# A change to a kernel

A Trainium2 kernel in raw Bass. Each change is traced through the code before it is run; then its result is given, and at the end why.

## The inputs

From the reference program:

~~~python
kernel_name = 'mk_cond_seq_d1_seqx_r2_a3c5b6'
~~~

The reference program's inputs, by name, type and shape:

~~~text
x: float32 [2, 2048, 576]
cond_1152: float32 [2, 576]
L0_cond_w_mod: float32 [576, 3456]
L0_cond_b_mod: float32 [3456]
L0_cond_w_qkv: float32 [576, 1728]
L0_cond_b_qkv: float32 [1728]
L0_cond_g_q: float32 [36]
L0_cond_g_k: float32 [36]
L0_cond_w_proj: float32 [576, 576]
L0_cond_b_proj: float32 [576]
L0_cond_w1: float32 [576, 2304]
L0_cond_b1: float32 [2304]
L0_cond_w2: float32 [2304, 576]
L0_cond_b2: float32 [576]
~~~

## The kernel

This version passes the check below. Parts that the changes do not touch are left out, as marked.

~~~python
import concourse.bass as bass
import numpy as np
from concourse import mybir
from collections import namedtuple
from contextlib import ExitStack
F32 = mybir.dt.float32
F32R = mybir.dt.float32r
F16 = mybir.dt.float16
BF16 = mybir.dt.bfloat16
I32 = mybir.dt.int32
ALU = mybir.AluOpType
ACT = mybir.ActivationFunctionType
AX = mybir.AxisListType
B, N, H = 2, 2048, 576
NH = 16
HD = H // NH
MLP = 4 * H
EPS = 1e-6
P = 128
KF = H // P
KT = H - KF * P
KC = KF + 1
CH = 512
TPC = CH // P
NCH = N // CH
NT = N // P
GH = 4
NG = NH // GH
GW = GH * HD
QK = 2 * GH
# ... lines 31 to 35 left out
SP = 112
FT = MLP // P
HALF = H // 2
WS = 64.0
STEPS = NT // 2
UNITS = GH * NCH
# ... lines 42 to 46 left out
def bcast(ap, axis, n):
    v = ap.unsqueeze(axis)
    shape = list(v.shape)
    shape[axis] = n
    return v.broadcast_to(shape)
class Start:
    AHEAD = 2
    SLICED = KC + 1
    COLS = 3 * GW
    def __init__(self, nc, ctx, keep, place, ps, wq, xhi, x, c, w_mod, b_mod, w_qkv, b_qkv, g_q, g_k, b2, gates_dram):
        sb = lambda n, s, d, at: place("st_" + n, s, d, at)
        sem = lambda n: ctx.enter_context(nc.semaphore("st_" + n))
        self.nc, self.keep, self.ps, self.wq = nc, keep, ps, wq
        self.c, self.w_mod, self.b_mod, self.w_qkv, self.b_qkv = c, w_mod, b_mod, w_qkv, b_qkv
        self.g_q, self.g_k, self.b2, self.gates_dram = g_q, g_k, b2, gates_dram
# ... lines 62 to 65 left out
        self.rows = (sb("rows_first", [P, KC * P], F32, 103168), sb("rows_rest", [P, KC * P], F32, 207104))
# ... lines 67 to 69 left out
        self.cT, self.eT, self.rT = (sb(n, [P, KC, B], F32, 157568 + 64 * i) for i, n in enumerate(("cT", "eT", "rT")))
        self.gain2 = sb("gain2", [P, 2, HD], F32, 157760)
        self.bound = sb("bound", [P, 2], F32, 158080)
# ... lines 73 to 79 stand in the diff
        self.lone_mean = sb("lone_mean", [P, 8], F32, 211072)
        self.c_loaded, self.small_loaded, self.b2_loaded = sem("c_loaded"), sem("small_loaded"), sem("b2_loaded")
        self.zeroed, self.exp_ready, self.silu_step, self.silu_ready = sem("zeroed"), sem("silu_exp"), sem("silu_step"), sem("silu_ready")
        self.gain_step, self.ident_zero, self.ident_done = sem("gain_step"), sem("ident_zero"), sem("ident_done")
# ... lines 84 to 89 stand in the diff
        self.w_loaded, self.w_sum, self.w_mean, self.w_centred, self.w_high, self.w_low = (
            sem("w_" + n) for n in ("loaded", "sum", "mean", "centred", "high", "low"))
    def load_c(self, sp):
        with self.nc.allow_non_contiguous_dma(reason="two short vectors"):
            for b in range(B):
                sp.dma_start(self.cT[:, 0:KF, b], self.c[b, 0:KF * P].rearrange("(k p) -> p k", p=P)).then_inc(self.c_loaded, 16)
                sp.dma_start(self.cT[0:KT, KF, b:b + 1], self.c[b, KF * P:H].rearrange("(p k) -> p k", k=1)).then_inc(self.c_loaded, 16)
    def load_first(self, sp):
# ... lines 98 to 100 left out
        sp.dma_start(wm[0:KT, KF, :], w[KF * P:H, :]).then_inc(self.wm_loaded[0][1], 16)
        sp.dma_start(wm[KT:KT + 1, KF, :], self.b_mod[0:2 * H].unsqueeze(0)).then_inc(self.wm_loaded[0][1], 16)
    def load_rest(self, sp):
        w = self.w_mod[:, 2 * H:6 * H]
        sp.wait_ge(self.rows_ready, 1)
        sp.dma_start(self.wm_low[:, :, :], w[0:3 * P, :].rearrange("(k p) n -> p k n", p=P)).then_inc(self.wm_loaded[1][0], 16)
        sp.dma_start(self.wm_mid[:, :], w[3 * P:4 * P, :]).then_inc(self.wm_loaded[1][1], 16)
# ... lines 108 to 113 stand in the diff
    def store_gates(self, sp):
        sp.wait_ge(self.gates_ready, 2)
        rows = self.gates_dram.rearrange("(b v n) -> b v n", b=B, v=3)
        for v, q, part in ((0, 0, 0), (1, 96, 0), (2, 96, 1)):
            for b in range(B):
                sp.dma_start(rows[b:b + 1, v, :], self.gate_rows[q + 16 * b:q + 16 * b + 1, part, :]).then_inc(self.gates_stored, 16)
    def of_group(self, ap, g):
        return ap.rearrange("p (t n) -> p t n", t=3)[:, :, g * GW:(g + 1) * GW]
    def load_group(self, sp, g):
        st = self.stage[g].rearrange("p k (t n) -> p k t n", t=3)
        for t in range(3):
            cols = slice(t * H + g * GW, t * H + (g + 1) * GW)
            sp.dma_start(st[:, 0:KF, t, :], self.w_qkv[0:KF * P, cols].rearrange("(k p) n -> p k n", p=P)).then_inc(self.landed[g], 16)
        tail, bias = self.of_group(self.w_qkv[KF * P:H, :], g), self.of_group(bcast(self.b_qkv, 0, KT), g)
        for p0, k, src in ((0, KF, tail), (KT, KF, tail), (0, KC, tail), (KT, KC, bias)):
            sp.dma_start(st[p0:p0 + KT, k, :, :], src).then_inc(self.landed[g], 16)
    def load_words(self, sp, n):
        g = self.AHEAD + n
        tail, bias = self.of_group(self.w_qkv[KF * P:H, :], g), self.of_group(bcast(self.b_qkv, 0, KT), g)
        part = lambda i, p0, p1: self.word[n][i][p0:p1, :].rearrange("p (t n) -> p t n", t=3)
        for k in range(KF):
            sp.dma_start(part(k, 0, P), self.of_group(self.w_qkv[k * P:(k + 1) * P, :], g)).then_inc(self.w_loaded, 16)
        for p0, i, src in ((0, KF, tail), (KT, KF, tail), (0, KC, tail), (KT, KC, bias)):
            sp.dma_start(part(i, p0, p0 + KT), src).then_inc(self.w_loaded, 16)
# ... lines 138 to 152 left out
        nc, keep, gain2, bound = self.nc, self.keep, self.gain2, self.bound
# ... lines 154 to 163 left out
    def rows_of(self, pe, s):
# ... lines 165 to 167 left out
        for k in range(KC):
# ... lines 169 to 172 left out
            rows = P if k < KF else KT + 1
# ... lines 174 to 178 left out
    def take_rows(self, act, s):
        n, rows = 32 * (2, 4)[s], self.rows[s]
# ... lines 181 to 190 left out
    def take_cols(self, act, s):
        act.wait_ge(self.turned, s + 1)
        vecs, cols = (2, 4)[s], self.keep.cols
        many = lambda ap, ks: ap.rearrange("p (k q b r) -> p q b k r", k=ks, q=vecs, b=B)[:, :, :, :, 0]
        parts = (((self.ps[:, 6, 0:64 * KC], 0, KC),), ((self.ps[:, 6, :], 0, KF), (self.ps[:, 7, 0:P], KF, KC)))[s]
        for v, add in ((0, 0.0), (1, 1.0)):
# ... lines 197 to 207 left out
    def centre(self, dve, g):
        nc, mean = self.nc, self.mean[g]
        whole = self.stage[g][:, :, 0:2 * GW].rearrange("p k (e d) -> p k e d", d=HD)
# ... lines 211 to 215 left out
    def cut_high(self, act, g):
        st, cols = self.stage[g], self.group_cols(g)
# ... lines 218 to 228 left out
    def cut_low(self, dve, g):
        st, cols, wq = self.stage[g], self.group_cols(g), self.wq
# ... lines 231 to 234 left out
    def slice_at(self, G, u, late=0):
# ... lines 236 to 247 left out
    def high_word(self, act, n, i):
        cols, word, wq = self.group_cols(self.AHEAD + n), self.word[n][i], self.wq
# ... lines 250 to 260 left out
    def low_word(self, dve, n, i):
        cols, word, wq = self.group_cols(self.AHEAD + n), self.word[n][i], self.wq
# ... lines 263 to 270 left out
def split_products(xhi, xlo, w, tokens, cols, bias=True):
    for k in range(KF):
        yield xhi[:, k, tokens], w[:, k, cols]
        yield xhi[:, k, tokens], w[:, KF + k, cols]
        yield xlo[:, k, tokens], w[:, k, cols]
    yield xhi[:, KF, tokens], w[:, 8, cols]
    if bias:
# ... lines 278 to 291 stand in the diff
        xhi = sb("xhi", [P, KC, N], F16, 34560)
        xlo = sb("xlo", [P, KC, N], F16, 55040)
        qk_even = sb("qk_even", [P, QK, N], F16, 75520)
        v32 = sb("v32", [P, 2 * NT, GH, HD], F32, 108288)
        qk_odd = sb("qk_odd", [P, QK, N], F16, 126720)
        stk = sb("stk", [P, 2, TPC, QK, P], F16, 126720)
# ... lines 298 to 303 left out
        aff = sb("aff", [P, 2, CH], F32, 188160)
# ... lines 305 to 309 left out
        xy = sb("xy", [P, KC * P], F32, 207104)
        nmv = sb("nmv", [P, NT, 2], F32, 209664)
        nrstd = sb("nrstd", [P, 2, NT], F32, 209792)
        tssq = sb("tssq", [P, 2, QK], F32, 209920)
        diag = sb("diag", [P, P], F16, 209984)
        nmax = sb("nmax", [P, 1], F32, 210240)
        mv = sb("mv", [P, TPC, 2], F32, 210272)
        rstd = sb("rstd", [P, 2, TPC], F32, 210304)
        ssq = sb("ssq", [P, 2, 2, TPC * QK], F32, 210336)
        stats = sb("stats", [P, TPC, 2, 6], F32, 210848)
        nstats = stats[:, 0, :, :]
        pgate = keep.gate[:, 16:20]
        qkT = (qk_even, qk_odd)
# ... lines 323 to 329 stand in the diff
        xt_ready, aff_ready, xhi_ready, xlo_ready = sem("xt"), sem("aff"), sem("xhi"), sem("xlo")
        qkv_ready, raw_ready = sem("qkv"), sem("raw")
        sq_ready, ssq_ready, msq_ready, hrstd_ready = sem("sq"), sem("ssq"), sem("msq"), sem("hrstd")
        yn_ready, yg_ready, high_ready, low_ready = sem("yn"), sem("yg"), sem("high"), sem("low")
        tq_stored = [sem("tq_stored0"), sem("tq_stored1")]
        scores_ready, exp_done, plo_ready, pv_done = sem("scores"), sem("exp"), sem("plo"), sem("pv")
# ... lines 336 to 343 stand in the diff
        word = xy[:, 0:H].rearrange("p (a n) -> p a n", a=2)
        word_hi, word_lo = wq[:, 0:2, 0:HALF], wq[:, 2:4, 0:HALF]
# ... lines 346 to 357 stand in the diff
            def load_x(t):
                if t >= 2:
                    sp.wait_ge(y_ready, t - 1)
                sp.dma_start(xin[:, (t % 2) * TPC:(t % 2 + 1) * TPC, :],
                             xf[t * CH:(t + 1) * CH, :].rearrange("(i p) n -> p i n", p=P)).then_inc(x_loaded[t % 2], 16)
# ... lines 363 to 372 left out
            start.load_first(sp)
            load_x(1)
            start.load_group(sp, 1)
# ... lines 376 to 383 stand in the diff
            sp.wait_ge(n_mv, 1)
            sp.dma_start(xy[:, 0:H], xf[N:N + P, :]).then_inc(n_loaded, 16)
# ... lines 386 to 388 left out
            for stored in tq_stored:
                sp.wait_ge(stored, 16 * TPC * NCH // 2)
            start.load_words(sp, 0)
            def store_sums(G, u):
                U = G * UNITS + u
                C, h = (G // NG) * NCH + u % NCH, (G % NG) * GH + u // NCH
                sp.wait_ge(oT_ready, U + 1 + OT)
                sp.wait_ge(oT_stored, OS * (U + OT))
                for part, p0 in ((0, 0), (1, RW)):
                    sp.dma_start(sums_dram[part, bass.ds(C, 1), bass.ds(h * HD, HD), :].rearrange("c d t -> (c d) t"),
                                 oT[p0:p0 + HD, :]).then_inc(oT_stored, 16)
                sp.dma_start(den_dram[bass.ds(C, 1), bass.ds(h, 1), :].rearrange("c h t -> (c h) t"),
                             oT[HD:RW, :]).then_inc(oT_stored, 16)
            def unit(G, u):
                U = G * UNITS + u
# ... lines 404 to 419 stand in the diff
                    if i == 0:
                        sp.wait_ge(n_lo, NT + 1)
                    else:
                        sp.wait_ge(w_low, i)
                    sp.dma_start(xy[0:src.shape[0], 0:H], src).then_inc(w_loaded, 16)
                if G == 1 and u == 0:
                    sp.wait_ge(scores_ready, UNITS * STEPS)
                    sp.wait_ge(start.w_loaded, 16 * 8)
                    start.load_words(sp, 1)
# ... lines 429 to 434 stand in the diff
                    store_sums((U - 1) // UNITS, (U - 1) % UNITS)
                if 0 <= i < SLICES:
                    src, half, r0, cols = slices[i]
                    n = src.shape[0]
                    sp.wait_ge(w_low, i + 1)
                    for h, part in enumerate((word_hi, word_lo)):
                        sp.dma_start(half[h, r0:r0 + n, cols].rearrange("p (a n) -> p a n", a=2), part[0:n]).then_inc(w_stored, 16)
                if G == GROUPS - 1:
# ... lines 443 to 451 stand in the diff
            store_sums(GROUPS - 1, UNITS - 1)
            sp.wait_ge(oT_stored, OS * (GROUPS * UNITS + OT))
            rest.sync(sp)
        @block.gpsimd
        def _(pool):
            gate = lambda n: pool.tensor_tensor(pgate[:, n:n + 1], keep.eps[:, 0:1], keep.eps[:, 0:1], ALU.add)
            def head(Hh):
                part, h = (Hh // GH) % 2, Hh % GH
                v = v32[:, part * NT:(part + 1) * NT, h, :]
                pool.wait_ge(pv_done, max(Hh - 1, 0) * NCH * STEPS + 1)
# ... lines 462 to 466 left out
                pool.tensor_tensor(v16[:, Hh % 2, :, RW:VW], v, v16[:, Hh % 2, :, 0:HD], ALU.subtract).then_inc(head_ready, 1)
# ... lines 468 to 486 left out
            def power(m):
                t, i0, i1 = PARTS[m]
                cols = slice(i0 * QK, i1 * QK)
# ... lines 490 to 506 left out
            for k in range(KC):
                pool.wait_ge(aff_ready, k + 1)
                pool.tensor_copy(xhi[:, k, 0:CH], aff[:, k % 2, :]).then_inc(xhi_ready, 1)
# ... lines 510 to 520 left out
            power(1)
            head_of(0, 0, NT // 2)
            power(2)
            tile_power(0)
            power(3)
            power(4)
# ... lines 527 to 544 stand in the diff
                    start.centre_word(pool, *start.slice_at(G, u))
                if G == GROUPS - 1:
                    rest.gpsimd_early(pool, u)
# ... lines 548 to 551 left out
        def _(act):
            def tile_high(X):
                act.wait_ge(t_yg, X + 1)
                act.wait_ge(t_stored, 16 * X + 16)
                act.copy(tstk[:, :, 1:1 + HD], txc[:, :, :]).then_inc(t_high, 1)
            def tile_high_again():
                act.copy(tstk[:, 0:GH, 1 + 2 * HD:SW], txc[:, 0:GH, :])
                act.copy(tstk[:, GH:QK, 1 + HD:1 + 2 * HD], txc[:, GH:QK, :]).then_inc(t_high, 1)
            def tile_v(X, row):
                act.wait_ge(t_mm, X + 1)
                act.activation(v32[:, bass.ds(row, 1), :, :].rearrange("p a h d -> p (a h d)"), tile_bank[:, 2 * GW:3 * GW],
                               ACT.Copy, scale=1.0 / WS)
            def tile_square(X):
                act.wait_ge(t_low, X + 1)
                act.wait_ge(t_high, 2 * X + 1)
                act.activation(txc[:, :, :].rearrange("p e d -> p (e d)"), tile_bank[:, 0:2 * GW], ACT.Square).then_inc(t_sq, 1)
            def keep_oT(U):
# ... lines 569 to 588 stand in the diff
                X = U + 1
                tail, fresh = G < GROUPS - 1, G < GROUPS - 2 or (G == GROUPS - 2 and not at_end)
                row = (G % 2) * NT if at_end else ((G + 1) % 2) * NT + u + 1
                for s in range(STEPS):
                    n = U * STEPS + s
                    if s == LAG and not first:
                        keep_oT(U)
                    act.wait_ge(scores_ready, n + 1)
                    if not first or s >= NP:
                        act.wait_ge(pv_done, n + 1 - NP + 1)
                    elif s == 0:
                        act.wait_ge(start.gates_stored, 16 * 3 * B)
                    act.activation(p[:, s % NP, :], ps[:, 2 * (s % 2):2 * (s % 2) + 2, :].rearrange("p a n -> p (a n)"),
                                   ACT.Exp).then_inc(exp_done, 1)
                    if tail and s == 0:
                        tile_high(U)
                    if tail and s == 1:
                        tile_high_again()
                    if fresh and s == 2:
# ... lines 608 to 618 stand in the diff
                        start.high_word(act, *start.slice_at(G, u, 1))
                    if G == GROUPS - 1:
                        rest.scalar_early(act, u, s)
            def affine(t, k):
# ... lines 623 to 628 left out
                act.activation(aff[:, n % 2, :], ps[:, 4 + n % 2, :], ACT.Identity,
                               bias=keep.cols[:, 0, 0, k:k + 1], scale=keep.cols[:, 0, 1, k:k + 1]).then_inc(aff_ready, 1)
                if t:
                    act.wait_ge(aff_ready, n + 1)
                    act.copy(xhi[:, k, t * CH:(t + 1) * CH], aff[:, n % 2, :]).then_inc(xhi_ready, 1)
            def raw(t, hh):
# ... lines 635 to 639 left out
                act.activation(v32[:, t * TPC + 2 * hh:t * TPC + 2 * hh + 2, :, :].rearrange("p i h d -> p i (h d)"),
                               ps[:, 2 * hh:2 * hh + 2, 2 * GW:3 * GW], ACT.Copy, scale=1.0 / WS).then_inc(raw_ready, 1)
# ... lines 642 to 647 left out
            def high(m):
# ... lines 649 to 654 left out
                part, heads = stk[:, t % 2, i0:i1, :, :], xc[:, t % 2, i0:i1, :, :]
# ... lines 656 to 707 left out
            for G in range(GROUPS):
                if G == 0:
                    unit(0, 0)
                sliced = min(max(SLICES - (G - SLICED) * UNITS, 0), UNITS) if G >= SLICED else 0
                if G == GROUPS - 1:
                    for u in range(UNITS - 1):
                        unit(G, u)
                elif G < 2:
                    for u in range(0 if G else 1, start.SLICED + 2):
# ... lines 717 to 722 stand in the diff
                else:
                    with act.Fori(0, sliced) as u:
                        unit(G, u, True)
                    with act.Fori(sliced, UNITS - 1) as u:
                        unit(G, u)
# ... lines 728 to 731 left out
        def _(dve):
            def tile_sum(X):
                dve.wait_ge(t_sq, X + 1)
                nc.vector.tensor_reduce(tssq[:, 0, :], txc[:, :, :], AX.X, ALU.add).then_inc(t_ssq, 1)
            def tile_normal(X):
                dve.wait_ge(t_rstd, X + 1)
                nc.vector.scalar_tensor_tensor(out=txc[:, :, :], in0=tile_bank[:, 0:2 * GW].rearrange("p (e d) -> p e d", e=QK), scalar=HD ** 0.5,
                                               in1=bcast(tssq[:, 1, :], 2, HD), op0=ALU.mult, op1=ALU.mult).then_inc(t_yn, 1)
                dve.wait_ge(t_yn, X + 2)
                nc.vector.tensor_tensor(txc[:, 0:GH, :], txc[:, 0:GH, :], bcast(keep.gain[:, :], 1, GH), ALU.mult).then_inc(t_yg, 1)
            def tile_low(X):
                dve.wait_ge(t_high, 2 * X + 2)
                for e, at in ((0, 1 + HD), (GH, 1 + 2 * HD)):
                    last = nc.vector.tensor_tensor(tstk[:, e:e + GH, at:at + HD], txc[:, e:e + GH, :], tstk[:, e:e + GH, 1:1 + HD], ALU.subtract)
                last.then_inc(t_low, 1)
# ... lines 747 to 754 stand in the diff
                for s in range(STEPS):
                    n = U * STEPS + s
                    dve.wait_ge(exp_done, n + 3)
                    high = p[:, s % NP, :].bitcast(BF16).rearrange("p (n t) -> p n t", t=2)[:, :, 1]
                    nc.vector.tensor_tensor(plo[:, s % NP, :], p[:, s % NP, :], high, ALU.subtract).then_inc(plo_ready, 1)
                    if tail and s == 1:
                        tile_low(U)
                    if s == 4 and start.slice_at(G, u):
                        start.sum_word(dve, *start.slice_at(G, u))
                    if s == 5 and start.slice_at(G, u, 1):
                        start.low_word(dve, *start.slice_at(G, u, 1))
                    if fresh and s == 3:
                        tile_sum(X)
                    if fresh and s == 6:
                        tile_normal(X)
                    if G == STATS_IN and s == 4:
                        dve.wait_ge(n_loaded, 16 * u + 16)
                        for h in range(2):
                            last = nc.vector.bn_stats(nstats[:, h, :], xy[:, h * HALF:(h + 1) * HALF])
                        last.then_inc(n_stats, 1)
# ... lines 775 to 785 stand in the diff
                        rest.vector_early(dve, u, s)
            nc.vector.memset(start.cT[KT:P, KF, :], 0.0).then_inc(start.zeroed, 1)
            nc.vector.memset(wq[KT:P, 9, :], 0.0).then_inc(start.blank, 1)
            nc.vector.memset(xlo[KT:P, KF, :], 1.0)
            nc.vector.memset(tstk[:, 0:GH, 0:1], 0.0)
# ... lines 791 to 799 stand in the diff
                dve.wait_ge(x_loaded[t % 2], 16 * (t // 2 + 1))
                if t:
                    dve.wait_ge(mv_ready, t)
                    dve.wait_ge(y_ready, t)
                nc.vector.memset(keep.gate[:, 23:24], 0.0)
# ... lines 805 to 822 left out
            def low_x(t, k):
                n, rows = t * KC + k, P if k < KF else KT
# ... lines 825 to 840 left out
            def low(m):
                t, i0, i1 = PARTS[m]
                part = stk[:, t % 2, i0:i1, :, :]
# ... lines 844 to 899 left out
            for G in range(GROUPS):
                with dve.If(dve_unsafe > 0):
                    with dve.Fori(0, GH * NT) as n:
                        g, h, i = G * GH * NT + n, n // NT, n % NT
                        dve.wait_ge(g_scores, g + 1)
                        nc.vector.tensor_reduce(nmax[:, 0:1], ps[:, 0:NCH, :].rearrange("p a n -> p (a n)"), AX.X, ALU.max,
                                                negate=True).then_inc(g_max, 1)
                        dve.wait_ge(g_max, g + 2)
# ... lines 908 to 917 stand in the diff
                    for u in range(start.SLICED + 2):
                        unit(G, u)
                    with dve.Fori(start.SLICED + 2, UNITS - 1) as u:
                        unit(G, u)
                elif sliced in (0, UNITS):
# ... lines 923 to 932 left out
        def _(pe):
            def scores(G, U, h, qc, s):
                pe.wait_ge(exp_done, U * STEPS + s + 1)
# ... lines 936 to 939 left out
                last.then_inc(scores_ready, 1)
            def sums(U, h, s):
                pe.wait_ge(plo_ready, U * STEPS + s + 1)
# ... lines 943 to 951 left out
                last.then_inc(pv_done, 1)
            def tile_products(X, t, G, some):
                ops = list(split_products(xhi, xlo, wq, bass.ds(t * P, P), slice(None)))
                g = G % NG
                if some.start == 0:
                    if isinstance(t, int) and t == 0 and G in (1, 2, 3):
# ... lines 958 to 977 stand in the diff
                    if k == 0:
                        pe.wait_ge(y_ready, t + 1)
# ... lines 980 to 1032 left out
            def attend(G, h, qc):
# ... lines 1034 to 1038 left out
                for s in range(STEPS):
# ... lines 1040 to 1044 left out
                    if fixed and u == 0 and G and s == 0:
                        pe.wait_ge(t_stored, 16 * G * NT + 16)
# ... lines 1047 to 1049 left out
                    elif s == LAG and fixed:
                        pe.wait_ge(head_ready, G * GH + h)
                    if s == LAG:
                        pe.wait_ge(oT_ready, U - 1 + OT)
                    if s >= LAG:
                        sums(U, h, s - LAG)
                    elif not first:
                        sums(U - 1, (h - 1) % GH if fixed and qc == 0 else h, s - LAG + STEPS)
                    if fresh and s < 2:
# ... lines 1059 to 1068 stand in the diff
                        g, h, i = G * GH * NT + n, n // NT, n % NT
                        if G == 0:
                            pe.wait_ge(raw_ready, 2 * NCH)
                            for stored in tq_stored:
# ... lines 1073 to 1080 stand in the diff
                            last = nc.tensor.matmul(ps[:, c, :], qkT[G % 2][0:RW, bass.ds(h, 1), bass.ds(i * P, P)].rearrange("p a n -> p (a n)"),
                                                    qkT[G % 2][0:RW, bass.ds(GH + h, 1), c * CH:(c + 1) * CH].rearrange("p a n -> p (a n)"),
# ... lines 1083 to 1089 stand in the diff
                    for u in range(UNITS):
                        attend(G, u // NCH, u % NCH)
                    continue
# ... lines 1093 to 1100 left out
def head_rows(k):
    f, end = k * P, min((k + 1) * P, H)
    while f < end:
        h, d = f // HD, f % HD
        heads = (end - f) // HD if d == 0 else 0
        width = heads * HD if heads else min(HD - d, end - f)
# ... lines 1107 to 1113 stand in the diff
    CHUNKS = B * NCH
    DW = NH * N // P
    SLICES = KC + 1 + KC * (MLP // H) + FT
# ... lines 1117 to 1124 left out
    def __init__(self, nc, ctx, keep, place, ps, ends, x, sums_dram, den_dram, rden_dram, out, halves, b1, gates_dram):
        sb = lambda n, s, d, at: place("ml_" + n, s, d, at)
        sem = lambda n: ctx.enter_context(nc.semaphore("ml_" + n))
        self.nc, self.keep, self.ps, self.ends = nc, keep, ps, ends
        self.xf = x.rearrange("b n h -> (b n) h")
        self.outf = out.rearrange("b n h -> (b n) h")
        self.sums_dram, self.den_dram, self.rden_dram, self.gates_dram = sums_dram, den_dram, rden_dram, gates_dram
        self.halves, self.b1 = halves, b1
# ... lines 1133 to 1137 left out
        self.tok = held[:, 0:TPC * KC * P].rearrange("p (i n) -> p i n", i=TPC)
        self.slot = held[:, :].rearrange("p (s v n) -> p s v n", s=2, v=3)
        self.xhi = sb("xhi", [P, KC, CH], F16, 75520)
        self.xlo = sb("xlo", [P, KC, CH], F16, 80640)
        self.aff = sb("aff", [P, 2, CH], F32, 85760)
        self.gates = sb("gates", [P, B, 3, H], F32, 89856)
        self.part = sb("part", [P, 2, H], F32, 103680)
# ... lines 1145 to 1150 left out
        self.stats = sb("stats", [P, TPC, 2, 6], F32, 209152)
        self.mv = sb("mv", [P, TPC, 2], F32, 209344)
        self.rstd = sb("rstd", [P, 2, TPC], F32, 209376)
        self.b1col = sb("b1col", [P, FT], F32, 209408)
        self.held_loaded, self.x_loaded, self.stored = [sem("held_loaded0"), sem("held_loaded1")], sem("x_loaded"), sem("stored")
# ... lines 1156 to 1159 left out
            sem("stats"), sem("mv"), sem("var"), sem("rstd"), sem("y"), sem("x1b"))
# ... lines 1161 to 1189 left out
    def load_sums(self, sp, J, ks):
        for k in ks:
            rows = P if k < KF else KT
            loaded = self.held_loaded[k % 2]
# ... lines 1194 to 1206 left out
    def load_wp(self, sp):
        wp, rows = self.wp, lambda half, r0, r1: self.halves.wp[half, r0:r1, :]
# ... lines 1209 to 1215 left out
    def load_w1(self, sp):
        w1, rows = self.w1, lambda half, r0, r1: self.halves.w1[half, r0:r1, :]
# ... lines 1218 to 1228 left out
    def sync_early(self, sp, u):
        ends = self.ends
# ... lines 1231 to 1271 left out
        last = self.CHUNKS - 1
# ... lines 1273 to 1309 left out
    def affine(self, act, J, k):
# ... lines 1311 to 1313 left out
        col = lambda v: self.keep.cols[:, J // NCH, v, k:k + 1]
# ... lines 1315 to 1323 left out
    def scalar(self, act):
        def gelu(J, f):
# ... lines 1326 to 1328 left out
            act.activation(self.g32[:, f % 2, :], self.up_bank(f), ACT.Gelu_apprx_tanh, bias=self.b1col[:, f:f + 1],
                           scale=1.0 / WS).then_inc(self.gelu_done, 1)
# ... lines 1331 to 1346 left out
    def low_o(self, dve, J, k):
        rows = P if k < KF else KT
# ... lines 1349 to 1395 left out
    def gate_part(self, dve, i, r, pair, b, v):
        dve.wait_ge(self.pair_ready, r + 1)
        gate = self.gates[:, b, v, :].rearrange("p (h n) -> p h n", h=2)
# ... lines 1399 to 1403 left out
    def low_x(self, dve, J, k):
        rows = P if k < KF else KT
# ... lines 1406 to 1408 left out
        nc, keep = self.nc, self.keep
# ... lines 1410 to 1493 left out
    def tensor(self, pe):
        nc, keep, ends = self.nc, self.keep, self.ends
# ... lines 1496 to 1538 left out
class Keep:
    def __init__(self, ctx, nc):
        sb = lambda n, s, d: ctx.enter_context(nc.sbuf_tensor(n, s, d))
        self.ident = sb("ident", [P, P], F32)
        self.ident16 = sb("ident16", [P, P], F16)
        self.power = sb("power", [P, TPC * QK], F32)
        self.eps = sb("eps", [P, TPC], F32)
        self.head_eps = sb("head_eps", [P, TPC * QK], F32)
        self.gate = sb("gate", [P, 28], F32)
        self.ones16 = sb("ones16", [P, 1], F16)
        self.gain = sb("gain", [P, HD], F32)
        self.unsafe = sb("unsafe", [P, 1], I32)
        self.cols = sb("cols", [P, B, 4, KC], F32)
def dit_block(nc, x, c, w_mod, b_mod, w_qkv, b_qkv, g_q, g_k, w_proj, b_proj, w1, b1, w2, b2, out, o_dram, gates_dram):
# ... lines 1553 to 1559 stand in the diff
    with ExitStack() as ctx:
        keep = Keep(ctx, nc)
        def place(name, shape, dtype, at):
            with ExitStack() as one:
# ... lines 1564 to 1570 stand in the diff
def kernel(**inputs):
    import numpy as _np
    import concourse.bacc as _bacc
# ... lines 1574 to 1582 left out
    gates_dram = nc.dram_tensor("gates_row", (B * 3 * H,), F32, kind="Internal").ap()
    dit_block(nc, *args, out, o_dram, gates_dram)
    return _run(nc, [arrays], core_ids=[0]).results[0]["out_0"]
~~~

## The check

Each version is built for the chip and then run in the instruction-level simulator with its race detector on. The run must end, and the outputs must be finite and agree with the reference within bounds. A version can fail by a data race, a semaphore race, a deadlock, NaN or inf, wrong values, a read of memory that it has not written, or a refusal by the build. The simulator fills memory that was never written with NaN and refuses most reads of bytes that still belong to an earlier tile. The race detector takes semaphore waits and drains, with what follows from them, as order. Queue order serves between TensorE's matmuls and transposes, except in the row-tile case below; on another engine it does not order a compute instruction's write after an earlier compute instruction's read, whatever the distance. It also counts as data races, when nothing orders them, two engines on one PSUM bank and 32-partition quadrant, reads included; two matmuls from different row tiles of one tiling mode into one bank and quadrant; and two Pool instructions in which different Q7 cores both read or both write the same 16 partitions, the cores being counted from each operand's start partition. A wait on an engine's compute instruction covers its earlier compute instructions. Most reads of SBUF or PSUM bytes last written under another tensor's name are refused, padding included.

## Change 1, to the kernel above

~~~diff
--- before.py
+++ after.py
@@ -73,7 +73,7 @@
         self.mean = [sb(f"mean{g}", [P, self.SLICED * 8], F32, 158144 + 192 * g) for g in range(self.AHEAD)]
         self.stage = [sb(f"stage{g}", [P, self.SLICED, self.COLS], F32, (126720, 192256)[g]) for g in range(self.AHEAD)]
         self.tails, self.bias_hi = xhi[:, 0, N - CH:N - CH + self.COLS], xhi[:, 1, N - CH:N - CH + self.COLS]
-        later = [sb(f"later{g}", [P, QK, N // 2], F32, at) for g, at in ((2, 126720), (3, 75520))]
+        later = self.later = [sb(f"later{g}", [P, QK, N // 2], F32, at) for g, at in ((2, 126720), (3, 75520))]
         self.word = [[t[:, i, N // 4:N // 4 + self.COLS] for i in range(self.SLICED)] for t in later]
         self.word_hi = [t[:, QK - 1, N // 4:N // 4 + self.COLS // 2].bitcast(F16) for t in later]
         self.lone = sb("lone", [P, 8], F32, 211040)
@@ -84,6 +84,7 @@
         self.wm_loaded = [[sem(f"wm{s}_loaded{n}") for n in range(2)] for s in range(2)]
         self.rows_ready, self.rows_taken, self.turned, self.cols_ready = sem("rows_ready"), sem("rows_taken"), sem("turned"), sem("cols_ready")
         self.gates_ready, self.gates_stored = sem("gates_ready"), sem("gates_stored")
+        self.mods_stored = sem("mods_stored")
         self.landed = [sem(f"landed{g}") for g in range(self.AHEAD)]
         self.blank, self.mean_ready, self.centred, self.high, self.low = sem("blank"), sem("mean"), sem("centred"), sem("high"), sem("low")
         self.ones_ready, self.stk_ready = sem("ones"), sem("stk_ready")
@@ -108,6 +109,10 @@
         sp.wait_ge(self.low, 1)
         sp.dma_start(self.wm_tail[0:KT, :], w[KF * P:H, :]).then_inc(self.wm_loaded[1][1], 16)
         sp.dma_start(self.wm_tail[KT:KT + 1, :], self.b_mod[2 * H:6 * H].unsqueeze(0)).then_inc(self.wm_loaded[1][1], 16)
+    def store_mods(self, sp, mods_dram):
+        sp.wait_ge(self.rows_taken, 1)
+        for n, q in ((0, 32), (1, 0)):
+            sp.dma_start(mods_dram[n:n + 1, :], self.rows[0][q + 16:q + 17, 0:H]).then_inc(self.mods_stored, 16)
     def load_b2(self, sp, free):
         sp.wait_ge(free, 3)
         sp.dma_start(self.b2_rows[96:P, :], bcast(self.b2, 0, 32)).then_inc(self.b2_loaded, 16)
@@ -278,14 +283,16 @@
         yield xlo[0:97, KF, tokens], w[0:97, 9, cols]
     else:
         yield xlo[:, KF, tokens], w[:, 8, cols]
-def attention_mlp(nc, keep, place, x, c, w_mod, b_mod, w_qkv, b_qkv, g_q, g_k, b2, sums_dram, den_dram, rden_dram, y_dram, out, halves,
+def attention_mlp(nc, keep, place, x, c, w_mod, b_mod, w_qkv, b_qkv, g_q, g_k, b2, sums_dram, den_dram, rden_dram, mods_dram, out, halves,
                   w_proj, b_proj, w1, b1, w2, gates_dram):
     with ExitStack() as ctx:
         sem = lambda n: ctx.enter_context(nc.semaphore("at_" + n))
         xf = x.rearrange("b n h -> (b n) h")
         GROUPS = B * NG
         TILES = (GROUPS - 1) * NT
-        STATS_IN, Y_IN, HATS_IN = NG - 4, NG - 3, NG - 2
+        STATS_IN, RSTD_IN, HATS_IN = NG - 4, NG - 3, NG - 2
+        HATS = 11
+        HOLE = HATS * P
         PARTS = [(t, 0, TPC) for t in range(NCH - 1)] + [(NCH - 1, 0, 2), (NCH - 1, 2, TPC)]
         sb = lambda n, s, d, at: place("at_" + n, s, d, at)
         wq = sb("wq", [P, 10, 3 * H], F16, 0)
@@ -323,7 +330,7 @@
         ps = ctx.enter_context(nc.psum_tensor("at_ps", [P, 8, 512], F32))
         mm_bank = lambda i: ps[:, i, :]
         acc = ps[:, 4:6, :].rearrange("p a n -> p (a n)")
-        hat_bank = ps[:, 6, :]
+        row_bank = ps[:, 6, :]
         tile_bank = ps[:, 7, :]
         x_loaded = [sem("x_loaded0"), sem("x_loaded1")]
         stats_ready, mv_ready, var_ready, rstd_ready, y_ready = sem("stats"), sem("mv"), sem("var"), sem("rstd"), sem("y")
@@ -336,8 +343,9 @@
         oT_ready, oT_stored = sem("oT"), sem("oT_stored")
         t_mm, t_sq, t_ssq, t_msq, t_rstd, t_yn, t_yg, t_high, t_low, t_stored = (
             sem("t_" + n) for n in ("mm", "sq", "ssq", "msq", "rstd", "yn", "yg", "high", "low", "stored"))
-        n_loaded, n_stats, n_mv, n_var, n_rstd, n_y, n_whole, n_stored = (
-            sem("n_" + n) for n in ("loaded", "stats", "mv", "var", "rstd", "y", "whole", "stored"))
+        n_loaded, n_stats, n_mv, n_var, n_rstd = (sem("n_" + n) for n in ("loaded", "stats", "mv", "var", "rstd"))
+        n_rows, n_hole, n_scaled, n_hat, n_hi, n_lo, n_turned = (
+            sem("n_" + n) for n in ("rows", "hole", "scaled", "hat", "hi", "lo", "turned"))
         w_loaded, w_high, w_low, w_stored = sem("w_loaded"), sem("w_high"), sem("w_low"), sem("w_stored")
         SLICED = NG
         SLICES = Mlp.SLICES
@@ -346,12 +354,20 @@
         slices = ([(w_proj[k * P:min((k + 1) * P, H), :], halves.wp, k * P, slice(0, H)) for k in range(KC)] + [(b_proj.unsqueeze(0), halves.wp, H, slice(0, H))] +
                   [(w1[k * P:min((k + 1) * P, H), c0:c0 + H], halves.w1, k * P, slice(c0, c0 + H)) for c0 in range(0, MLP, H) for k in range(KC)] +
                   [(w2[f * P:(f + 1) * P, :], halves.w2, f * P, slice(0, H)) for f in range(FT)])
-        ny_loaded, n_turned, n_aff, n_hi, n_lo = (sem("n_" + n) for n in ("y_loaded", "turned", "aff", "hi", "lo"))
         vh_ready, head_ready, first_head = sem("vh"), sem("head"), sem("first_head")
         g_scores, g_max, g_diag, g_row, g_done = sem("g_scores"), sem("g_max"), sem("g_diag"), sem("g_row"), sem("g_done")
-        ends = Ends(t_mm, t_yn, t_stored, scores_ready, head_ready, pv_done, exp_done, oT_ready, oT_stored, n_lo)
+        ends = Ends(t_mm, t_yn, t_stored, scores_ready, head_ready, pv_done, exp_done, oT_ready, oT_stored)
         start = Start(nc, ctx, keep, place, ps, wq, xhi, x, c, w_mod, b_mod, w_qkv, b_qkv, g_q, g_k, b2, gates_dram)
         rest = Mlp(nc, ctx, keep, place, ps, ends, x, sums_dram, den_dram, rden_dram, out, halves, b1, gates_dram)
+        hat_hi, hat_lo = ([qkT[(G + 1) % 2][:, e, HOLE:N] for G in (HATS_IN, HATS_IN + 1)] for e in range(2))
+        scale_row, shift_row = ([t[:, e:e + 2, HOLE // 2:HOLE // 2 + HALF] for t in (start.later[HATS_IN % 2], start.later[1 - HATS_IN % 2])] for e in (2, 4))
+        halved = lambda ap: ap.rearrange("p (a n) -> p a n", a=2)
+        def hat_of(G, u):
+            if G == HATS_IN and (not isinstance(u, int) or u < HATS):
+                return u
+            if G == HATS_IN + 1 and (not isinstance(u, int) or u < NT - HATS):
+                return u + HATS
+            return None
         block = ctx.enter_context(nc.Block())
         @block.sync
         def _(sp):
@@ -376,8 +392,10 @@
             load_x(2)
             start.load_rest(sp)
             load_x(3)
+            start.store_mods(sp, mods_dram)
             start.load_b2(sp, y_ready)
             sp.wait_ge(start.rows_ready, 2)
+            sp.wait_ge(start.mods_stored, 16 * 2)
             turn_heads(0)
             turn_heads(1)
             start.store_gates(sp)
@@ -404,16 +422,14 @@
                 if G == STATS_IN and u:
                     sp.wait_ge(n_mv, u + 1)
                     sp.dma_start(xy[:, 0:H], xf[bass.ds(N + u * P, P), :]).then_inc(n_loaded, 16)
-                if G == Y_IN:
+                r = hat_of(G, u)
+                if r is not None:
                     if u == 0:
-                        sp.wait_ge(n_mv, NT + 1)
-                    sp.wait_ge(n_stored, 16 * u + 16)
-                    sp.dma_start(xy[:, 0:H], xf[bass.ds(N + u * P, P), :]).then_inc(n_loaded, 16)
-                if G == HATS_IN:
-                    if u == 0:
-                        sp.wait_ge(n_stored, 16 * NT + 16)
-                    sp.wait_ge(n_lo, u + 1)
-                    sp.dma_start(xy[:, :], y_dram[bass.ds(u * P, P), :]).then_inc(ny_loaded, 16)
+                        sp.wait_ge(scores_ready, G * UNITS * STEPS)
+                        both = start.later[G % 2][:, 2:6, HOLE // 2:HOLE // 2 + HALF]
+                        sp.dma_start(both, bcast(mods_dram.rearrange("v (a n) -> (v a) n", a=2), 0, P)).then_inc(n_rows, 16)
+                    sp.wait_ge(n_lo, r + 1)
+                    sp.dma_start(xy[:, 0:H], xf[N + r * P:N + r * P + P, :]).then_inc(n_loaded, 16)
                 i = U - SLICED * UNITS
                 if 0 <= i < SLICES:
                     src = slices[i][0]
@@ -429,6 +445,8 @@
                 if G < GROUPS - 1:
                     sp.wait_ge(t_low, U + 2)
                     sp.wait_ge(t_high, 2 * U + 3)
+                    if G in (HATS_IN, HATS_IN + 1) and u == HATS:
+                        sp.wait_ge(n_turned, 32 * (HATS if G == HATS_IN else NT) + 32)
                     sp.dma_start_transpose(qkT[(G + 1) % 2][:, :, bass.ds(u * P, P)],
                                            tstk[:, :, :].rearrange("p e n -> p (e n)")).then_inc(t_stored, 16)
                 if U:
@@ -443,9 +461,10 @@
                     if u == 0:
                         sp.wait_ge(w_stored, 32 * SLICES + 32)
                     rest.sync_early(sp, u)
-                if G == Y_IN:
-                    sp.wait_ge(n_whole, u + 1)
-                    sp.dma_start(y_dram[bass.ds(u * P, P), :], xy[:, :]).then_inc(n_stored, 16)
+                if r is not None:
+                    sp.wait_ge(n_lo, r + 2)
+                    for part, whole in ((hat_hi, xhi), (hat_lo, xlo)):
+                        sp.dma_start_transpose(whole[:, :, r * P:(r + 1) * P], part[G - HATS_IN]).then_inc(n_turned, 16)
             for G in range(GROUPS):
                 for u in range(UNITS):
                     unit(G, u)
@@ -527,18 +546,16 @@
             head_of(1, NT // 2, NT)
             for U in range(GROUPS * UNITS):
                 G, u = U // UNITS, U % UNITS
-                if G == Y_IN:
-                    if u == 0:
-                        pool.wait_ge(n_mv, NT + 1)
-                        pool.tensor_tensor(nrstd[:, 0, :], nmv[:, :, 1], keep.eps[:, 0:1].broadcast_to([P, NT]), ALU.add).then_inc(n_var, 1)
-                        pool.wait_ge(n_var, 1)
-                        pool.tensor_tensor(nrstd[:, 1, :], nrstd[:, 0, :], keep.power[:, 0:NT], ALU.pow).then_inc(n_rstd, 1)
-                        pool.wait_ge(n_rstd, 1)
-                        gate(2)
-                    pool.wait_ge(n_loaded, 16 * (NT + u + 1))
-                    pool.tensor_scalar(xy[:, 0:H], xy[:, 0:H], nmv[:, u, 0:1], nrstd[:, 1, u:u + 1], ALU.subtract, ALU.mult).then_inc(n_y, 1)
-                    pool.wait_ge(n_y, u + 1)
-                    pool.tensor_copy(xy[:, H:KC * P], xy[:, KF * P:H]).then_inc(n_whole, 1)
+                if U == RSTD_IN * UNITS:
+                    pool.wait_ge(n_mv, NT + 1)
+                    pool.tensor_tensor(nrstd[:, 0, :], nmv[:, :, 1], keep.eps[:, 0:1].broadcast_to([P, NT]), ALU.add).then_inc(n_var, 1)
+                    pool.wait_ge(n_var, 1)
+                    pool.tensor_tensor(nrstd[:, 1, :], nrstd[:, 0, :], keep.power[:, 0:NT], ALU.pow).then_inc(n_rstd, 1)
+                if u == 0 and hat_of(G, u) is not None:
+                    n = G - HATS_IN
+                    pool.wait_ge(n_rows, 16 * (n + 1))
+                    pool.tensor_scalar(scale_row[n], scale_row[n], 1.0, None, ALU.add)
+                    pool.memset(hat_lo[n][:, H:KC * P], 1.0).then_inc(n_hole, 1)
                 if U + 1 < TILES:
                     tile_power(U + 1)
                 if start.slice_at(G, u):
@@ -569,20 +586,16 @@
                 act.wait_ge(pv_done, U * STEPS + 1)
                 act.wait_ge(oT_stored, (U + 1) * OS)
                 act.copy(oT[:, :], acc[0:VW, bass.ds(((U + 1) % 2) * CH, CH)]).then_inc(oT_ready, 1)
-            def hats(u, ks):
-                col = lambda v, k: keep.cols[:, 1, v, k:k + 1]
-                for k in ks:
-                    act.wait_ge(n_turned, 2 * u + (1 if k < KF else 2))
-                    act.activation(xy[:, k * P:(k + 1) * P], hat_bank[:, (k % KF) * P:(k % KF + 1) * P], ACT.Identity,
-                                   bias=col(0, k), scale=col(1, k)).then_inc(n_aff, 1)
-            def hats_high(u):
-                act.wait_ge(n_aff, (u + 1) * KC)
-                act.copy(xhi[:, :, bass.ds(u * P, P)], xy[:, :].rearrange("p (k n) -> p k n", k=KC)).then_inc(n_hi, 1)
+            def hat_high(n, r):
+                act.wait_ge(n_hat, r + 1)
+                act.wait_ge(n_turned, 32 * r + 32)
+                act.copy(hat_hi[n][:, 0:H], xy[:, 0:H])
+                act.copy(hat_hi[n][:, H:KC * P], xy[:, KF * P:H]).then_inc(n_hi, 1)
             def word_high(i):
                 act.wait_ge(w_loaded, 16 * i + 16)
                 act.wait_ge(w_stored, 32 * i + 32)
                 act.activation(word_hi, word, ACT.Copy, scale=WS).then_inc(w_high, 1)
-            def unit(G, u, sliced=False):
+            def unit(G, u, sliced=False, hat=None):
                 U = G * UNITS + u
                 at_end = isinstance(u, int) and u == UNITS - 1
                 first = isinstance(u, int) and U == 0
@@ -608,11 +621,8 @@
                         tile_v(X, row)
                     if fresh and s == 3:
                         tile_square(X)
-                    if G == HATS_IN and s == 5:
-                        hats(u, range(KF))
-                    if G == HATS_IN and s == 7:
-                        hats(u, (KF,))
-                        hats_high(u)
+                    if hat is not None and s == 6:
+                        hat_high(G - HATS_IN, hat)
                     if sliced and s == 5:
                         word_high(U - SLICED * UNITS)
                     if s == 5 and start.slice_at(G, u, 1):
@@ -717,6 +727,12 @@
                         unit(G, u)
                     with act.Fori(start.SLICED + 2, UNITS - 1) as u:
                         unit(G, u)
+                elif G in (HATS_IN, HATS_IN + 1):
+                    done = HATS if G == HATS_IN else NT - HATS
+                    with act.Fori(0, done) as u:
+                        unit(G, u, hat=hat_of(G, u))
+                    with act.Fori(done, UNITS - 1) as u:
+                        unit(G, u)
                 elif sliced in (0, UNITS):
                     with act.Fori(0, UNITS - 1) as u:
                         unit(G, u, sliced > 0)
@@ -747,8 +763,23 @@
             def word_lower(i):
                 dve.wait_ge(w_high, i + 1)
                 nc.vector.scalar_tensor_tensor(out=word_lo, in0=word, scalar=WS, in1=word_hi, op0=ALU.mult, op1=ALU.subtract).then_inc(w_low, 1)
+            def hat_scaled(n, r):
+                if isinstance(r, int) and r in (0, HATS):
+                    dve.wait_ge(n_hole, n + 1)
+                    dve.wait_ge(n_rstd, 1)
+                dve.wait_ge(n_loaded, 16 * (NT + r + 1))
+                nc.vector.scalar_tensor_tensor(out=halved(xy[:, 0:H]), in0=halved(xy[:, 0:H]), scalar=nmv[:, r, 0:1], in1=scale_row[n],
+                                               op0=ALU.subtract, op1=ALU.mult).then_inc(n_scaled, 1)
+            def hat_shifted(n, r):
+                dve.wait_ge(n_scaled, r + 1)
+                nc.vector.scalar_tensor_tensor(out=halved(xy[:, 0:H]), in0=halved(xy[:, 0:H]), scalar=nrstd[:, 1, r:r + 1], in1=shift_row[n],
+                                               op0=ALU.mult, op1=ALU.add).then_inc(n_hat, 1)
+            def hat_lower(n, r):
+                dve.wait_ge(n_hi, r + 1)
+                nc.vector.tensor_tensor(hat_lo[n][:, 0:H], xy[:, 0:H], hat_hi[n][:, 0:H], ALU.subtract).then_inc(n_lo, 1)
             def unit(G, u, sliced=False):
                 U = G * UNITS + u
+                r = hat_of(G, u)
                 at_end = isinstance(u, int) and u == UNITS - 1
                 X = U + 1
                 tail, fresh = G < GROUPS - 1, G < GROUPS - 2 or (G == GROUPS - 2 and not at_end)
@@ -775,11 +806,12 @@
                     if G == STATS_IN and s == 5:
                         dve.wait_ge(n_stats, u + 1)
                         nc.vector.bn_aggr(nmv[:, u, :], nstats.rearrange("p a b -> p (a b)")).then_inc(n_mv, 1)
-                    if G == HATS_IN and s == 7:
-                        tok = bass.ds(u * P, P)
-                        dve.wait_ge(n_hi, u + 1)
-                        nc.vector.tensor_tensor(xlo[:, 0:KF, tok], xy[:, 0:KF * P].rearrange("p (k n) -> p k n", k=KF), xhi[:, 0:KF, tok], ALU.subtract)
-                        nc.vector.tensor_tensor(xlo[0:KT, KF, tok], xy[0:KT, KF * P:], xhi[0:KT, KF, tok], ALU.subtract).then_inc(n_lo, 1)
+                    if r is not None and s == 4:
+                        hat_scaled(G - HATS_IN, r)
+                    if r is not None and s == 5:
+                        hat_shifted(G - HATS_IN, r)
+                    if r is not None and s == 7:
+                        hat_lower(G - HATS_IN, r)
                     if sliced and s == 5:
                         word_lower(U - SLICED * UNITS)
                     if G == GROUPS - 1:
@@ -791,9 +823,8 @@
             nc.vector.memset(tstk[:, GH:QK, 0:1], 1.0)
             nc.vector.memset(tstk[:, :, SW:P], 0.0)
             for n, (s_, credit) in enumerate(((exp_done, 2), (pv_done, 1), (oT_ready, OT), (oT_stored, OS * OT), (g_max, 1),
-                                               (t_stored, 16), (t_high, 1), (t_yn, 1), (t_low, 1), (n_mv, 1), (n_lo, 1))):
+                                               (t_stored, 16), (t_high, 1), (t_yn, 1), (t_low, 1), (n_mv, 1), (n_lo, 1), (n_turned, 32))):
                 nc.vector.memset(keep.gate[:, n:n + 1], 0.0).then_inc(s_, credit)
-            nc.vector.memset(keep.gate[:, 21:22], 0.0).then_inc(n_stored, 16)
             nc.vector.memset(keep.gate[:, 22:23], 0.0).then_inc(w_stored, 32)
             rest.credits()
             def stats_of(t):
@@ -908,10 +939,10 @@
                         nc.vector.tensor_scalar(diag[:, :], keep.ident16[:, :], nmax[:, 0:1], None, ALU.mult).then_inc(g_diag, 1)
                         dve.wait_ge(g_row, g + 1)
                         nc.vector.tensor_copy(qkT[G % 2][0:1, bass.ds(h, 1), bass.ds(i * P, P)].rearrange("p a n -> p (a n)"),
-                                              hat_bank[0:1, 0:P]).then_inc(g_done, 1)
+                                              row_bank[0:1, 0:P]).then_inc(g_done, 1)
                     dve.nop()
                 sliced = min(max(SLICES - (G - SLICED) * UNITS, 0), UNITS) if G >= SLICED else 0
-                if G in (STATS_IN, GROUPS - 1):
+                if G in (STATS_IN, HATS_IN, HATS_IN + 1, GROUPS - 1):
                     for u in range(UNITS - 1):
                         unit(G, u)
                 elif G == 1:
@@ -958,20 +989,13 @@
                         pe.wait_ge(*((start.low, 2) if G == 1 else (start.w_low, start.SLICED * (G - 1))))
                     pe.wait_ge(t_yn, X + 1)
                     if G == NG:
-                        pe.wait_ge(n_lo, t + 2)
+                        pe.wait_ge(n_turned, 32 * t + 64)
                 for n in some:
                     l, rhs = ops[n]
                     last = nc.tensor.matmul(tile_bank[:, 0:3 * GW], l, rhs[:, g * 3 * GW:(g + 1) * 3 * GW],
                                             start=(n == 0), stop=(n == len(ops) - 1))
                 if some.stop == len(ops):
                     last.then_inc(t_mm, 1)
-            def hat_turns(u, ks):
-                pe.wait_ge(ny_loaded, 16 * u + 16)
-                if KF in ks:
-                    pe.wait_ge(n_aff, u * KC + KF)
-                for k in ks:
-                    last = nc.tensor.transpose(hat_bank[:, (k % KF) * P:(k % KF + 1) * P], xy[:, k * P:(k + 1) * P], keep.ident[:, :])
-                last.then_inc(n_turned, 1)
             def turn(t, ks):
                 for k in ks:
                     n = t * KC + k
@@ -1059,10 +1083,6 @@
                         tile_products(U + 1, 0 if at_end else u + 1, G + (2 if at_end else 1), range(7 * s, 7 * s + 7))
                     if G == GROUPS - 1 and fixed:
                         rest.tensor_early(pe, u, s)
-                    if G == HATS_IN and s == 4:
-                        hat_turns(u, range(KF))
-                    if G == HATS_IN and s == 7:
-                        hat_turns(u, (KF,))
             for G in range(GROUPS):
                 with pe.If(pe_unsafe > 0):
                     with pe.Fori(0, GH * NT) as n:
@@ -1073,8 +1093,6 @@
                                 pe.wait_ge(stored, 16 * TPC * NCH // 2)
                         else:
                             pe.wait_ge(t_stored, 16 * G * NT + 16)
-                        if G == HATS_IN + 1:
-                            pe.wait_ge(n_aff, NT * KC)
                         pe.wait_ge(exp_done, G * UNITS * STEPS + 2)
                         pe.wait_ge(g_max, g + 1)
                         for c in range(NCH):
@@ -1083,7 +1101,7 @@
                                                     start=True, stop=True)
                         last.then_inc(g_scores, 1)
                         pe.wait_ge(g_diag, g + 1)
-                        nc.tensor.matmul(hat_bank[0:1, 0:P], keep.ones16[:, 0:1], diag[:, :], start=True, stop=True).then_inc(g_row, 1)
+                        nc.tensor.matmul(row_bank[0:1, 0:P], keep.ones16[:, 0:1], diag[:, :], start=True, stop=True).then_inc(g_row, 1)
                     pe.wait_ge(g_done, (G + 1) * GH * NT)
                     pe.nop()
                 if G == GROUPS - 1:
@@ -1107,7 +1125,7 @@
         yield f - k * P, f - k * P + width, h, max(heads, 1)
         f += width
 Halves = namedtuple("Halves", "wp w1 w2")
-Ends = namedtuple("Ends", "t_mm t_yn t_stored scores_ready head_ready pv_done exp_done oT_ready oT_stored n_lo")
+Ends = namedtuple("Ends", "t_mm t_yn t_stored scores_ready head_ready pv_done exp_done oT_ready oT_stored")
 class Mlp:
     UNITS_DONE = B * NG * UNITS
     TILES = (B * NG - 1) * NT
@@ -1553,7 +1571,7 @@
     sums_dram = nc.dram_tensor("head_sums", (2, B * NCH, H, CH), F32, kind="Internal").ap()
     den_dram = nc.dram_tensor("head_den", (B * NCH, NH, CH), F32, kind="Internal").ap()
     rden_dram = nc.dram_tensor("head_rden", (B * NCH, NH, CH), F32, kind="Internal").ap()
-    y_dram = nc.dram_tensor("normal_rows", (N, KC * P), F32, kind="Internal").ap()
+    mods_dram = nc.dram_tensor("mod_rows", (2, H), F32, kind="Internal").ap()
     halves = Halves(nc.dram_tensor("w_proj_halves", (2, H + 1, H), F16, kind="Internal").ap(),
                     nc.dram_tensor("w1_halves", (2, H, MLP), F16, kind="Internal").ap(),
                     nc.dram_tensor("w2_halves", (2, MLP, H), F16, kind="Internal").ap())
@@ -1564,7 +1582,7 @@
                 if at:
                     one.enter_context(nc.sbuf_tensor(name + "_below", [P, at // 4], F32))
                 return one.enter_context(nc.sbuf_tensor(name, shape, dtype))
-        attention_mlp(nc, keep, place, x, c, w_mod, b_mod, w_qkv, b_qkv, g_q, g_k, b2, sums_dram, den_dram, rden_dram, y_dram, out, halves,
+        attention_mlp(nc, keep, place, x, c, w_mod, b_mod, w_qkv, b_qkv, g_q, g_k, b2, sums_dram, den_dram, rden_dram, mods_dram, out, halves,
                       w_proj, b_proj, w1, b1, w2, gates_dram)
 _INS = ["x", "cond_1152"] + ["L0_cond_" + n for n in
         ("w_mod", "b_mod", "w_qkv", "b_qkv", "g_q", "g_k", "w_proj", "b_proj", "w1", "b1", "w2", "b2")]
~~~

### Trace

1. Inventory, in the diff's order.
- `later` becomes `self.later`; semaphore `mods_stored` and `store_mods` are new (`rows[0]` to `mods_dram`).
- `Y_IN` becomes `RSTD_IN` (1); `HATS = 11`, `HOLE = 1408`; `hat_bank` is renamed `row_bank` (bank 6).
- Semaphores n_y, n_whole, n_stored, y_loaded and n_aff go; n_rows, n_hole, n_scaled and n_hat come. `Ends` loses n_lo.
- `hat_hi/lo`, `scale_row`, `shift_row` and `hat_of` are new.
- SP: modulation rows, x tile loads, two DMA transposes per tile into xhi/xlo.
- Pool: rstd, scale + 1, memset of 1.0. ScalarE: `hat_high`, new Fori split. VectorE: three hat steps, a credit for n_turned in place of the one for n_stored, groups 2 and 3 unrolled.
- PE: waits n_turned instead of n_lo; `hat_turns` and the n_aff wait go. `y_dram` becomes `mods_dram`.

2. Geometry. H=576, KC*P=640, N-HOLE=640, so the hole is one [128, 640] F16 row per e. For G=2, `qkT[1]` is qk_odd at 126720, and `later[0]` is at 126720 too. A later row is 1024 F32 = 4096 bytes, as is a qk row. Scale sits at e=2,3, F32 704:992, bytes 2816 to 3968; shift at e=4,5; hat_hi at e=0 and hat_lo at e=1, bytes 2816 to 4096. None overlap. For G=3, `later[3 % 2]` and `scale_row[1]` both name the tensor at 75520, qk_even, which is `qkT[0]`. The two expressions agree.

3. Is the hole free when filled? At (2,0) SP waits `scores_ready, G * UNITS * STEPS` = 256, all scores of units 0..31, the last readers of group 1's qk_odd. At (3,0) it is 384, covering group 2's reads of qk_even. Earlier gate-path reads on PE are covered, coming earlier on that engine. Old transposes into the hole had landed, since PE waited `t_stored, 16 * G * NT + 16` before those scores.

4. Is the hole released in time? The tile transpose of unit u writes tokens 128u, and u=11 is the first to reach 1408. There SP waits `n_turned` 32*11+32 = 384; credit 32 plus 11 tiles at 32 is 384. In G=3 it waits 544 = 32 + 16*32. VectorE's last row reads precede n_lo, and SP waited `n_lo, r + 2`. Units 11..15 rewrite every e over 1408..2047 under the qk name, so later scores do not meet bytes named st_later.

5. Source rows. `take_cols` reads layout (q b r) with r=16, so batch 1 of vector q is at 32q+16. `store_mods` puts q=32 (scale) in row 0 and q=0 (shift) in row 1; the broadcast load puts row 0 at e=2,3 and row 1 at e=4,5. `take_rows` is left out, so where rows_taken is incremented cannot be seen. rows_first is 103168..105728, inside qk_even; SP waits `mods_stored, 16 * 2` before `turn_heads(0)`. Before that, `load_rest` is gated only by rows_ready, and store_mods comes behind it; wm_low is 27648 bytes, which fits below 103168 if it begins at 75520, but its address is left out.

6. Pool at U=32 waits n_rows 16, adds 1.0 to the scale, sets hat_lo[:, 576:640] to 1.0, and increments n_hole. VectorE waits n_hole 1 at r=0 and 2 at r=11; its units in G=2,3 run in Python range, so `isinstance(r, int)` holds. n_rstd follows n_mv 17 = credit 1 + 16, which also orders VectorE's own nmv writes. Pool only touches SBUF.

7. Does the removed SP wait on n_mv leave xy open? The load for r=0 writes xy after bn_stats of u=15. SP passed `t_low, U + 2` = 33 in unit 31, an increment from VectorE's unit 31, which comes after bn_stats of unit 15 on that engine. The read is covered. n_loaded is 256 after the stats, and r=0 waits 272, r=15 waits 512: one load in flight at a time, since each load waits n_lo r+1.

8. One tile, r=5 (unit 37). SP loads on n_lo 6. VectorE s=4 scales on n_loaded 352, s=5 waits n_scaled 6 and gives n_hat 6. ScalarE s=6 waits n_hat 6 and n_turned 192 (credit 32 + 5 tiles), copies 0:576 and the tail to 576:640, and gives n_hi 6. VectorE s=7 writes hat_lo and n_lo becomes 7, SP's r+2. Both transposes go out. The next xy load follows the subtraction; ScalarE's reads come before n_hi. hat_lo's rewrite is behind ScalarE's n_turned wait. Middle and last trips keep these offsets.

9. Could it lock? VectorE at s=5 needs exp 5, which ScalarE issues before its s=6 wait. SP blocks until s=7 of its own unit, but its tile transpose and sums store are already issued, and ScalarE's next `t_stored` need is that transpose. Pool's stop at U=32 needs only units 0..31 and SP's unit 31, whose tile_power(32) was issued earlier. No cycle appears.

10. Arithmetic: ((x-mean)*(1+scale))*rstd + shift is the old affine. After transposition, partitions 64..127 of block 4 hold the tail again in xhi and 1.0 in xlo, as `memset(xlo[KT:P, KF, :], 1.0)` had it. Mean, scale and data APs are [128,2,288] or [128,1], all starting in one quadrant.

11. xhi/xlo overwritten early? In (2,u) the hat replaces tokens of tile u, last read by products X=U in unit U-1; SP's `t_low, U + 2` follows those products through the tile chain. Tiles 11..15 fall in G=3, after group 3's products. PE for group 4 tile t waits 32t+64, which is credit plus t+1 tiles. At (3,10) it needs r=11, made at (3,0).

12. DMA transpose rules: F16, 128 partitions, SBUF destination, issued from SP. The Trainium skill's DMA page warns that transposes on two streams corrupt each other; here all printed ones are on SP's queue. Source start 126720+2816 and destination 34560+256r are multiples of 32.

13. ScalarE's `Fori(0, done)` gives a register u; `hat_of` returns u or u+11, and waits take expressions. Fori(done, 15) follows, and the closing unit is left out but was there before. Five semaphores leave and five come. Gate column 11 is new; `rest.credits` is left out, so other use of it is unseen. Any use of `ends.n_lo` in the omitted Mlp lines would stop the build, but none is printed. The final `n_lo, NT + 1` = 17 is met, and sliced loads start at U=64.

14. Weighing: no printed line gives a race, a missing count or a stale read. The riskiest access is the use of live qk buffers as scratch, closed by `scores_ready, G * UNITS * STEPS` going in and the `n_turned` wait at `u == HATS` coming out. What remains is the hidden rows_first neighbours and a possible leftover `ends.n_lo`. The forecast is a pass.

Verdict before the run: it passes the check (chance of passing: 83 in 100).

### Result

The version passed the check. It also gave the right result on a Trainium2 chip.

## Why change 1 passed

A near version failed with a data race:

~~~text
RaceCondition: Single-core race (core 0)
WRITE(at_qk_odd) without proper synchronization with prior op READ(at_qk_odd) that updates at_n_turned to 368, but this WRITE only waited on at_n_turned >= 352. Both are SDMA packets (numbered per (queue, engine) ring, over the whole run, in the order their producers registered them): prior is packets on HWDGE queue of SP (qSPDynamicHW) engines 0,1,2,3,4,5,6,7,8,9,10,11,12,13,14,15 (#288 on engine 0); current is packets on HWDGE queue of SP (qSPDynamicHW) engines 0,1,2,3,4,5,6,7,8,9,10,11,12,13,14,15 (#290 on engine 0): the two DMAs spray these bytes over their engines differently (or the simu [cut]
[cut]
~~~

From that version to this one:

~~~diff
--- before.py
+++ after.py
@@ -446,4 +446,6 @@
                     sp.wait_ge(t_low, U + 2)
                     sp.wait_ge(t_high, 2 * U + 3)
+                    if G in (HATS_IN, HATS_IN + 1) and u == HATS:
+                        sp.wait_ge(n_turned, 32 * (HATS if G == HATS_IN else NT) + 32)
                     sp.dma_start_transpose(qkT[(G + 1) % 2][:, :, bass.ds(u * P, P)],
                                            tstk[:, :, :].rearrange("p e n -> p (e n)")).then_inc(t_stored, 16)
~~~

The hat scratch `hat_hi`/`hat_lo` is tokens 1408 to 2047 of the qk buffer that the tile transposes are filling. Unit `u == HATS` (11) is the first whose transpose writes token 1408. Before it, SP waits `n_turned` for 32 * 11 + 32 = 384 in group 2 and 32 * 16 + 32 = 544 in group 3. Each is the credit of 32 plus every hat transpose, two of 16 per tile.

The near version lacks only that wait. Its newest knowledge of `n_turned` likely came through `hat_high` of tile 10, which waits 32 * 10 + 32 = 352. The message says 352 as well. The read it names, the one taking the count to 368, is likely tile 10's `hat_hi` transpose; the write is likely unit 11's tile transpose into `at_qk_odd`. Both sit on SP's queue.

The deciding rule is the DMA page's: across engines only the full completion count orders DMAs, not a shared queue. That page also says a later descriptor's completion implies that earlier reads on the same ring finished. The message gives, as the first of two alternatives (the second is cut off), that the two DMAs spray these bytes differently over the engines, and nothing orders DMAs across engines.

Filling the hole is safe because SP first waits `scores_ready` for 256 or 384. The `xy` load waits `n_lo` for `r + 1` and the hat transposes wait for `r + 2`; the rewrite of the hat rows is guarded by the `n_turned` wait in `hat_high`.

The trace in hindsight. The forecast was right. Step 4 decided it: it found 384 and 544 at `u == HATS`, the line whose absence gave the near version's race, and step 14 ranked this release among the riskiest accesses.

Step 5 is false where it says `load_rest` "is gated only by rows_ready": the method also has `sp.wait_ge(self.low, 1)` before the `wm_tail` loads.

Steps 5 and 13 rested on left-out lines: where `rows_taken` rises, the address of `wm_low`, the gate columns in `rest.credits`, and any leftover `ends.n_lo`. The build and check settle that no fault arises from them in this version.

To carry over. When a change borrows part of a live buffer as the source of DMAs, find the first later DMA that writes that part and check that it waits for the full completion count of every DMA reading it, since being issued on the same queue orders its writes after their reads only within one engine's ring, and the packets may be spread over the engines differently.
